# Deeper staging rings for the bilinear kernel weights and the gathered embeddings, with the low-part split of the weights shared between the Vector and GpSimd engines

A Trainium2 kernel in raw Bass, reviewed for correctness before it was run.

## The reference

~~~python
import numpy as np
import jax
import jax.numpy as jnp
def _softmax(x, axis=-1):
    return jax.nn.softmax(x, axis=axis)
def _gelu(x):
    return jax.nn.gelu(x, approximate=True)
def _silu(x):
    return jax.nn.silu(x)
def _sigmoid(x):
    return jax.nn.sigmoid(x)
def _layernorm(x, axis=-1, eps=1e-05):
    m = jnp.mean(x, axis=axis, keepdims=True)
    v = jnp.var(x, axis=axis, keepdims=True)
    return (x - m) / jnp.sqrt(v + eps)
def _scatter_add(tgt, idx, src, axis=0):
    return tgt.at[idx].add(src)
def _segment_sum(src, seg, n):
    return jax.ops.segment_sum(src, seg, n)
kernel_name = 'mk_dlrm_tower_d1_rec_r8_5de726'
def setup_inputs(seed: int=0):
    np.random.seed(seed)
    _w = jnp.asarray
    def _rec_inputs():
        import jax
        import jax.numpy as jnp
        _tk = jax.random.key(seed)
        dense_ctx = jax.random.normal(jax.random.fold_in(_tk, 190), (1024, 16), jnp.float32)
        ids = jnp.stack([jax.random.randint(jax.random.fold_in(_tk, 200 + f), (1024,), 0, v, jnp.int32) for f, v in enumerate([125000, 125000, 12500, 1250, 1000, 1000, 12500, 1000, 1250, 1250, 125000, 12500, 1250, 1000, 12500, 1250, 1250, 1250, 1000, 1250, 1250, 1250, 1250, 1000, 1000, 1000, 1250, 12500, 12500, 1250, 12500, 1250])], axis=1)
        tbl_0 = 0.05 * jax.random.normal(jax.random.fold_in(_tk, 500 + 0), (125000, 64), jnp.float32)
        tbl_1 = 0.05 * jax.random.normal(jax.random.fold_in(_tk, 500 + 1), (125000, 64), jnp.float32)
        tbl_2 = 0.05 * jax.random.normal(jax.random.fold_in(_tk, 500 + 2), (12500, 64), jnp.float32)
        tbl_3 = 0.05 * jax.random.normal(jax.random.fold_in(_tk, 500 + 3), (1250, 64), jnp.float32)
        tbl_4 = 0.05 * jax.random.normal(jax.random.fold_in(_tk, 500 + 4), (1000, 64), jnp.float32)
        tbl_5 = 0.05 * jax.random.normal(jax.random.fold_in(_tk, 500 + 5), (1000, 64), jnp.float32)
        tbl_6 = 0.05 * jax.random.normal(jax.random.fold_in(_tk, 500 + 6), (12500, 64), jnp.float32)
        tbl_7 = 0.05 * jax.random.normal(jax.random.fold_in(_tk, 500 + 7), (1000, 64), jnp.float32)
        tbl_8 = 0.05 * jax.random.normal(jax.random.fold_in(_tk, 500 + 8), (1250, 64), jnp.float32)
        tbl_9 = 0.05 * jax.random.normal(jax.random.fold_in(_tk, 500 + 9), (1250, 64), jnp.float32)
        tbl_10 = 0.05 * jax.random.normal(jax.random.fold_in(_tk, 500 + 10), (125000, 64), jnp.float32)
        tbl_11 = 0.05 * jax.random.normal(jax.random.fold_in(_tk, 500 + 11), (12500, 64), jnp.float32)
        tbl_12 = 0.05 * jax.random.normal(jax.random.fold_in(_tk, 500 + 12), (1250, 64), jnp.float32)
        tbl_13 = 0.05 * jax.random.normal(jax.random.fold_in(_tk, 500 + 13), (1000, 64), jnp.float32)
        tbl_14 = 0.05 * jax.random.normal(jax.random.fold_in(_tk, 500 + 14), (12500, 64), jnp.float32)
        tbl_15 = 0.05 * jax.random.normal(jax.random.fold_in(_tk, 500 + 15), (1250, 64), jnp.float32)
        tbl_16 = 0.05 * jax.random.normal(jax.random.fold_in(_tk, 500 + 16), (1250, 64), jnp.float32)
        tbl_17 = 0.05 * jax.random.normal(jax.random.fold_in(_tk, 500 + 17), (1250, 64), jnp.float32)
        tbl_18 = 0.05 * jax.random.normal(jax.random.fold_in(_tk, 500 + 18), (1000, 64), jnp.float32)
        tbl_19 = 0.05 * jax.random.normal(jax.random.fold_in(_tk, 500 + 19), (1250, 64), jnp.float32)
        tbl_20 = 0.05 * jax.random.normal(jax.random.fold_in(_tk, 500 + 20), (1250, 64), jnp.float32)
        tbl_21 = 0.05 * jax.random.normal(jax.random.fold_in(_tk, 500 + 21), (1250, 64), jnp.float32)
        tbl_22 = 0.05 * jax.random.normal(jax.random.fold_in(_tk, 500 + 22), (1250, 64), jnp.float32)
        tbl_23 = 0.05 * jax.random.normal(jax.random.fold_in(_tk, 500 + 23), (1000, 64), jnp.float32)
        tbl_24 = 0.05 * jax.random.normal(jax.random.fold_in(_tk, 500 + 24), (1000, 64), jnp.float32)
        tbl_25 = 0.05 * jax.random.normal(jax.random.fold_in(_tk, 500 + 25), (1000, 64), jnp.float32)
        tbl_26 = 0.05 * jax.random.normal(jax.random.fold_in(_tk, 500 + 26), (1250, 64), jnp.float32)
        tbl_27 = 0.05 * jax.random.normal(jax.random.fold_in(_tk, 500 + 27), (12500, 64), jnp.float32)
        tbl_28 = 0.05 * jax.random.normal(jax.random.fold_in(_tk, 500 + 28), (12500, 64), jnp.float32)
        tbl_29 = 0.05 * jax.random.normal(jax.random.fold_in(_tk, 500 + 29), (1250, 64), jnp.float32)
        tbl_30 = 0.05 * jax.random.normal(jax.random.fold_in(_tk, 500 + 30), (12500, 64), jnp.float32)
        tbl_31 = 0.05 * jax.random.normal(jax.random.fold_in(_tk, 500 + 31), (1250, 64), jnp.float32)
        _rk = jax.random.fold_in(_tk, 7)
        W_top1 = 0.0441942 * jax.random.normal(jax.random.fold_in(_tk, 801), (512, 512), jnp.float32)
        W_top2 = 0.0441942 * jax.random.normal(jax.random.fold_in(_tk, 802), (512, 256), jnp.float32)
        W_top3 = 0.0625 * jax.random.normal(jax.random.fold_in(_tk, 803), (256, 1), jnp.float32)
        b_top1 = jnp.zeros((512,), jnp.float32)
        b_top2 = jnp.zeros((256,), jnp.float32)
        return (dense_ctx, ids, tbl_0, tbl_1, tbl_2, tbl_3, tbl_4, tbl_5, tbl_6, tbl_7, tbl_8, tbl_9, tbl_10, tbl_11, tbl_12, tbl_13, tbl_14, tbl_15, tbl_16, tbl_17, tbl_18, tbl_19, tbl_20, tbl_21, tbl_22, tbl_23, tbl_24, tbl_25, tbl_26, tbl_27, tbl_28, tbl_29, tbl_30, tbl_31, W_top1, b_top1, W_top2, b_top2, W_top3)
    dense_ctx, ids, tbl_0, tbl_1, tbl_2, tbl_3, tbl_4, tbl_5, tbl_6, tbl_7, tbl_8, tbl_9, tbl_10, tbl_11, tbl_12, tbl_13, tbl_14, tbl_15, tbl_16, tbl_17, tbl_18, tbl_19, tbl_20, tbl_21, tbl_22, tbl_23, tbl_24, tbl_25, tbl_26, tbl_27, tbl_28, tbl_29, tbl_30, tbl_31, W_top1, b_top1, W_top2, b_top2, W_top3 = _rec_inputs()
    def _L0_rec_setup():
        import jax, jax.numpy as jnp
        import numpy as np
        B = 256
        NUM_FIELDS = 32
        EMBED = 64
        P = NUM_FIELDS * (NUM_FIELDS - 1) // 2
        _ROW, _COL = np.triu_indices(NUM_FIELDS, k=1)
        ROW_IDX = jnp.asarray(_ROW, dtype=jnp.int32)
        COL_IDX = jnp.asarray(_COL, dtype=jnp.int32)
        key = jax.random.key(seed)
        k1, k2 = jax.random.split(key)
        emb_inputs = jax.random.normal(k1, (B, NUM_FIELDS, EMBED), dtype=jnp.float32)
        fan_in = P * EMBED
        fan_out = EMBED
        std = float(np.sqrt(2.0 / (fan_in + fan_out)))
        kernel = jax.random.normal(k2, (EMBED, P, EMBED), dtype=jnp.float32) * std
        return {'emb_inputs': emb_inputs, 'kernel': kernel}
    _L0_rec_all = _L0_rec_setup()
    _L0_rec_in = {k: v for k, v in _L0_rec_all.items() if k in ('kernel',)}
    del _L0_rec_all
    return {'dense_ctx': dense_ctx, 'ids': ids, 'tbl_0': tbl_0, 'tbl_1': tbl_1, 'tbl_2': tbl_2, 'tbl_3': tbl_3, 'tbl_4': tbl_4, 'tbl_5': tbl_5, 'tbl_6': tbl_6, 'tbl_7': tbl_7, 'tbl_8': tbl_8, 'tbl_9': tbl_9, 'tbl_10': tbl_10, 'tbl_11': tbl_11, 'tbl_12': tbl_12, 'tbl_13': tbl_13, 'tbl_14': tbl_14, 'tbl_15': tbl_15, 'tbl_16': tbl_16, 'tbl_17': tbl_17, 'tbl_18': tbl_18, 'tbl_19': tbl_19, 'tbl_20': tbl_20, 'tbl_21': tbl_21, 'tbl_22': tbl_22, 'tbl_23': tbl_23, 'tbl_24': tbl_24, 'tbl_25': tbl_25, 'tbl_26': tbl_26, 'tbl_27': tbl_27, 'tbl_28': tbl_28, 'tbl_29': tbl_29, 'tbl_30': tbl_30, 'tbl_31': tbl_31, 'W_top1': W_top1, 'b_top1': b_top1, 'W_top2': W_top2, 'b_top2': b_top2, 'W_top3': W_top3, 'L0_rec_kernel': _L0_rec_in['kernel']}
def reference(dense_ctx, ids, tbl_0, tbl_1, tbl_2, tbl_3, tbl_4, tbl_5, tbl_6, tbl_7, tbl_8, tbl_9, tbl_10, tbl_11, tbl_12, tbl_13, tbl_14, tbl_15, tbl_16, tbl_17, tbl_18, tbl_19, tbl_20, tbl_21, tbl_22, tbl_23, tbl_24, tbl_25, tbl_26, tbl_27, tbl_28, tbl_29, tbl_30, tbl_31, W_top1, b_top1, W_top2, b_top2, W_top3, L0_rec_kernel):
    import jax
    import jax.numpy as jnp
    def _L0_rec_ref(emb_inputs, kernel):
        import jax, jax.numpy as jnp
        import numpy as np
        B = 256
        NUM_FIELDS = 32
        EMBED = 64
        P = NUM_FIELDS * (NUM_FIELDS - 1) // 2
        _ROW, _COL = np.triu_indices(NUM_FIELDS, k=1)
        ROW_IDX = jnp.asarray(_ROW, dtype=jnp.int32)
        COL_IDX = jnp.asarray(_COL, dtype=jnp.int32)
        p = emb_inputs[:, ROW_IDX]
        q = emb_inputs[:, COL_IDX]
        return jnp.einsum('bne,hne,bnh->bn', p, kernel, q)
    e = jnp.stack([tbl_0[ids[:, 0]], tbl_1[ids[:, 1]], tbl_2[ids[:, 2]], tbl_3[ids[:, 3]], tbl_4[ids[:, 4]], tbl_5[ids[:, 5]], tbl_6[ids[:, 6]], tbl_7[ids[:, 7]], tbl_8[ids[:, 8]], tbl_9[ids[:, 9]], tbl_10[ids[:, 10]], tbl_11[ids[:, 11]], tbl_12[ids[:, 12]], tbl_13[ids[:, 13]], tbl_14[ids[:, 14]], tbl_15[ids[:, 15]], tbl_16[ids[:, 16]], tbl_17[ids[:, 17]], tbl_18[ids[:, 18]], tbl_19[ids[:, 19]], tbl_20[ids[:, 20]], tbl_21[ids[:, 21]], tbl_22[ids[:, 22]], tbl_23[ids[:, 23]], tbl_24[ids[:, 24]], tbl_25[ids[:, 25]], tbl_26[ids[:, 26]], tbl_27[ids[:, 27]], tbl_28[ids[:, 28]], tbl_29[ids[:, 29]], tbl_30[ids[:, 30]], tbl_31[ids[:, 31]]], axis=1)
    z = _L0_rec_ref(e, L0_rec_kernel)
    z = z.reshape(z.shape[0], -1)
    h = jnp.concatenate([z, dense_ctx], axis=1)
    h = jnp.maximum(h @ W_top1 + b_top1, 0.0)
    h = jnp.maximum(h @ W_top2 + b_top2, 0.0)
    y = h @ W_top3
    return y
_drawn_inputs = setup_inputs
def setup_inputs(seed=0):
    import zlib
    import numpy as np
    out = dict(_drawn_inputs(seed))
    spreads = {'b_top1': (0.0, 0.1), 'b_top2': (0.0, 0.1)}
    factors = {'tbl_0': 8.0,
     'tbl_1': 8.0,
     'tbl_2': 8.0,
     'tbl_3': 8.0,
     'tbl_4': 8.0,
     'tbl_5': 8.0,
     'tbl_6': 8.0,
     'tbl_7': 8.0,
     'tbl_8': 8.0,
     'tbl_9': 8.0,
     'tbl_10': 8.0,
     'tbl_11': 8.0,
     'tbl_12': 8.0,
     'tbl_13': 8.0,
     'tbl_14': 8.0,
     'tbl_15': 8.0,
     'tbl_16': 8.0,
     'tbl_17': 8.0,
     'tbl_18': 8.0,
     'tbl_19': 8.0,
     'tbl_20': 8.0,
     'tbl_21': 8.0,
     'tbl_22': 8.0,
     'tbl_23': 8.0,
     'tbl_24': 8.0,
     'tbl_25': 8.0,
     'tbl_26': 8.0,
     'tbl_27': 8.0,
     'tbl_28': 8.0,
     'tbl_29': 8.0,
     'tbl_30': 8.0,
     'tbl_31': 8.0,
     'L0_rec_kernel': 8.0}
    for name, (base, spread) in spreads.items():
        noise = np.random.default_rng([zlib.crc32(name.encode()), seed]).standard_normal(out[name].shape)
        drawn = base * np.exp(spread * noise) if base else spread * noise
        out[name] = jnp.asarray(drawn.astype(out[name].dtype))
    for name, factor in factors.items():
        out[name] = (out[name] * factor).astype(out[name].dtype)
    return out
~~~

## The kernel before

This version passed the check below.

~~~python
from contextlib import ExitStack
import numpy as np
import concourse.bass as bass
from concourse import mybir
F32 = mybir.dt.float32
F32R = mybir.dt.float32r
I32 = mybir.dt.int32
ALU = mybir.AluOpType
ACT = mybir.ActivationFunctionType
P = 128
BATCH, FIELDS, EMBED, DENSE = 1024, 32, 64, 16
HIDDEN1, HIDDEN2 = 512, 256
HALVES = 2
HB = BATCH // HALVES
SUBS = HB // P
TILES = BATCH // P
COUPLES = FIELDS // 2
BLOCKS = [(j, m) for j in range(1, FIELDS) for m in range((j + 1) // 2)]
NBLK = len(BLOCKS)
QUAD = 4
QUADS = NBLK // QUAD
DUOS = NBLK // 2
GROUP_QUADS = P // (2 * QUAD)
GROUPS = QUADS // GROUP_QUADS
CHUNK_QUADS = 4
CHUNKS = QUADS // CHUNK_QUADS
MT1, MT2 = HIDDEN1 // P, HIDDEN2 // P
K_RING, S_RING, E_RING, G_RING, Y_RING = 3, 4, 3, 3, 4
def pair_index(i, j):
    return i * (2 * FIELDS - i - 1) // 2 + j - i - 1
def z_row(q, s):
    g, r = divmod(q, GROUP_QUADS * QUAD)
    return g, 32 * (r % QUAD) + 2 * (r // QUAD) + s
LONE = [q for q, (j, m) in enumerate(BLOCKS) if 2 * m + 1 == j]
FIRST_BLOCK = [next(q for q, (j, _) in enumerate(BLOCKS) if j // 2 == m) for m in range(COUPLES)]
END_BLOCK = FIRST_BLOCK[1:] + [NBLK]
def couple_quad(h, m):
    need = h * QUADS + FIRST_BLOCK[m] // QUAD
    ahead = 0 if h == 0 and m < 6 else 2
    return max(need - ahead, 0)
COUPLES_AT = [[] for _ in range(HALVES * QUADS)]
for _h in range(HALVES):
    for _m in range(COUPLES):
        COUPLES_AT[couple_quad(_h, _m)].append((_h, _m))
HEAD_AT = {QUADS + 3 + n: ("l1", n) for n in range(MT1)}
HEAD_AT |= {QUADS + 3 + MT1 + 2 + n: ("l2", n) for n in range(MT2)}
HEAD_AT[QUADS + 3 + MT1 + 2 + MT2 + 2] = ("l3", 0)
HEAD_STEPS = MT1 + MT2 + 1
def interaction_tower(nc, ids, tables, dense_rows, k_blocks, w1, b1, w2, b2, w3, ident, selector, y):
    ctx = ExitStack()
    with ctx:
        def sb(name, shape, dt=F32):
            return ctx.enter_context(nc.sbuf_tensor(name, shape, dt))
        def pb(name, shape):
            return ctx.enter_context(nc.psum_tensor(name, shape, F32))
        def sem(name):
            return ctx.enter_context(nc.semaphore(name))
        ids_sb = sb("ids_sb", [P, TILES, FIELDS], I32)
        ident_sb = sb("ident_sb", [P, P])
        sel_sb = sb("sel_sb", [P, GROUP_QUADS, 32])
        b1_sb = sb("b1_sb", [P, MT1])
        b2_sb = sb("b2_sb", [P, MT2])
        w1_sb = sb("w1_sb", [P, GROUPS, HIDDEN1])
        w2_sb = sb("w2_sb", [P, MT1, HIDDEN2])
        w3_sb = sb("w3_sb", [P, MT2])
        gathered = sb("gathered", [P, G_RING, SUBS, P])
        k_raw = sb("k_raw", [P, K_RING, CHUNK_QUADS, QUAD * P])
        k_hi = sb("k_hi", [P, S_RING, QUAD * P], F32R)
        k_lo = sb("k_lo", [P, S_RING, QUAD * P], F32R)
        emb = sb("emb", [P, HALVES, COUPLES, HB])
        split = sb("split", [P, E_RING, 2, HB], F32R)
        prod = sb("prod", [P, Y_RING, 2 * HB])
        z_sb = sb("z_sb", [P, GROUPS, HB])
        h1_sb = sb("h1_sb", [P, MT1, HB])
        h2_sb = sb("h2_sb", [P, MT2, HB])
        y_sb = sb("y_sb", [P, TILES])
        bil = [pb(f"bil{i}", [P, 2 * HB]) for i in range(2)]
        z_ps = [pb(f"z_ps{i}", [P, HB]) for i in range(2)]
        couple_ps = pb("couple_ps", [P, HB])
        head_ps = pb("head_ps", [P, HB])
        ids_loaded = sem("ids_loaded")
        consts_loaded = sem("consts_loaded")
        head_loaded = sem("head_loaded")
        couple_gathered = [sem(f"couple_gathered{i}") for i in range(G_RING)]
        k_loaded = [sem(f"k_loaded{i}") for i in range(K_RING)]
        couple_transposed = sem("couple_transposed")
        emb_kept = sem("emb_kept")
        emb_lo = sem("emb_lo")
        k_hi_ready = sem("k_hi_ready")
        k_lo_ready = sem("k_lo_ready")
        block_done = sem("block_done")
        duo_multiplied = sem("duo_multiplied")
        quad_reduced = sem("quad_reduced")
        z_copied = sem("z_copied")
        dense_placed = [sem(f"dense_placed{g}") for g in range(GROUPS)]
        head_done = sem("head_done")
        head_kept = sem("head_kept")
        y_stored = sem("y_stored")
        def rows_placed(h, g):
            return 16 * (h + 1) * sum(z_row(q, 1)[0] == g for q in LONE)
        block = ctx.enter_context(nc.Block())
        @block.sync
        def _(sp):
            sp.dma_start(ids_sb[:, :, :], ids.rearrange("(p t) f -> p t f", p=P)).then_inc(ids_loaded, 16)
            def load_chunk(n):
                if n >= K_RING:
                    sp.wait_ge(k_hi_ready, (n - K_RING + 1) * CHUNK_QUADS)
                    sp.wait_ge(k_lo_ready, (n - K_RING + 1) * CHUNK_QUADS)
                c = n % CHUNKS
                src = k_blocks[:, c * CHUNK_QUADS * QUAD * P:(c + 1) * CHUNK_QUADS * QUAD * P]
                for d in range(2):
                    dst = k_raw[d * EMBED:(d + 1) * EMBED, n % K_RING, :, :].rearrange("p q n -> p (q n)")
                    sp.dma_start(dst, src).then_inc(k_loaded[n % K_RING], 16)
            def place_dense(group):
                h, g = divmod(group, GROUPS)
                sp.wait_ge(z_copied, group + 1)
                for f, q in enumerate(LONE):
                    zg, row = z_row(q, 1)
                    if zg == g:
                        sp.dma_start(z_sb[row:row + 1, g, :], dense_rows[f:f + 1, h * HB:(h + 1) * HB])\
                          .then_inc(dense_placed[g], 16)
            load_chunk(0)
            sp.dma_start(ident_sb[:, :], ident).then_inc(consts_loaded, 16)
            sp.dma_start(sel_sb[:, :, :], selector.rearrange("p (k c) -> p k c", c=32)).then_inc(consts_loaded, 16)
            load_chunk(1)
            load_chunk(2)
            sp.dma_start(w1_sb[:, :, :], w1.rearrange("(g p) n -> p g n", p=P)).then_inc(head_loaded, 16)
            sp.dma_start(w2_sb[:, :, :], w2.rearrange("(g p) n -> p g n", p=P)).then_inc(head_loaded, 16)
            sp.dma_start(w3_sb[:, :], w3).then_inc(head_loaded, 16)
            sp.dma_start(b1_sb[:, :], b1).then_inc(head_loaded, 16)
            sp.dma_start(b2_sb[:, :], b2).then_inc(head_loaded, 16)
            for n in range(K_RING, HALVES * CHUNKS):
                group, left = divmod(n - 3, GROUP_QUADS // CHUNK_QUADS)
                if left == 0 and group >= 1:
                    place_dense(group - 1)
                load_chunk(n)
            place_dense(HALVES * GROUPS - 1)
            sp.wait_ge(head_kept, HALVES * HEAD_STEPS)
            sp.dma_start(y.rearrange("(p t) o -> p (t o)", p=P), y_sb[:, :]).then_inc(y_stored, 16)
            sp.wait_ge(y_stored, 16)
        @block.gpsimd
        def _(pool):
            pool.wait_ge(ids_loaded, 16)
            for h in range(HALVES):
                for m in range(COUPLES):
                    n = h * COUPLES + m
                    if n >= G_RING:
                        pool.wait_ge(couple_transposed, n - G_RING + 1)
                    for s in range(2):
                        for t in range(SUBS):
                            f = 2 * m + s
                            pool.indirect_dma_start(
                                gathered[:, n % G_RING, t, s * EMBED:(s + 1) * EMBED], None, tables[f],
                                bass.IndirectOffsetOnAxis(ap=ids_sb[:, h * SUBS + t, f:f + 1], axis=0),
                            ).then_inc(couple_gathered[n % G_RING], 16)
        @block.scalar
        def _(act):
            def split_hi(q):
                chunk = q // CHUNK_QUADS
                act.wait_ge(k_loaded[chunk % K_RING], 32 * (chunk // K_RING + 1))
                if q >= S_RING:
                    act.wait_ge(block_done, QUAD * (q - S_RING + 1))
                act.activation(k_hi[:, q % S_RING, :], k_raw[:, chunk % K_RING, q % CHUNK_QUADS, :], ACT.Copy)\
                   .then_inc(k_hi_ready, 1)
            def keep_couple(h, m):
                n = h * COUPLES + m
                act.wait_ge(couple_transposed, n + 1)
                if n >= E_RING:
                    ph, pm = divmod(n - E_RING, COUPLES)
                    act.wait_ge(block_done, ph * NBLK + END_BLOCK[pm])
                act.activation(emb[:, h, m, :], couple_ps[:, :], ACT.Copy)
                if m > 0:
                    act.activation(split[0:EMBED, n % E_RING, 0, :], couple_ps[0:EMBED, :], ACT.Copy)
                act.activation(split[EMBED:P, n % E_RING, 1, :], couple_ps[EMBED:P, :], ACT.Copy).then_inc(emb_kept, 1)
            def copy_z(group):
                act.wait_ge(quad_reduced, (group + 1) * GROUP_QUADS)
                if group >= GROUPS:
                    act.wait_ge(head_done, (group // GROUPS - 1) * HEAD_STEPS + MT1)
                act.activation(z_sb[:, group % GROUPS, :], z_ps[group % 2][:, :], ACT.Copy).then_inc(z_copied, 1)
            def keep_head(h, kind, n, bank):
                step = {"l1": n, "l2": MT1 + n, "l3": MT1 + MT2}[kind]
                act.wait_ge(head_done, h * HEAD_STEPS + step + 1)
                if kind == "l1":
                    act.activation(h1_sb[:, n, :], bank, ACT.Relu, bias=b1_sb[:, n:n + 1]).then_inc(head_kept, 1)
                elif kind == "l2":
                    act.activation(h2_sb[:, n, :], bank, ACT.Relu, bias=b2_sb[:, n:n + 1]).then_inc(head_kept, 1)
                else:
                    act.activation(y_sb[:, h * SUBS:(h + 1) * SUBS], bank[:, 0:SUBS], ACT.Copy).then_inc(head_kept, 1)
            act.wait_ge(head_loaded, 16 * 5)
            split_hi(0)
            split_hi(1)
            for q in range(HALVES * QUADS):
                for h, m in COUPLES_AT[q]:
                    keep_couple(h, m)
                if q + 2 < HALVES * QUADS:
                    split_hi(q + 2)
                if q and q % GROUP_QUADS == 0:
                    copy_z(q // GROUP_QUADS - 1)
                if q in HEAD_AT:
                    keep_head(0, *HEAD_AT[q], head_ps[:, :])
            copy_z(HALVES * GROUPS - 1)
            for n in range(MT1):
                keep_head(HALVES - 1, "l1", n, bil[n // 2][:, n % 2 * HB:(n % 2 + 1) * HB])
            for n in range(MT2):
                keep_head(HALVES - 1, "l2", n, z_ps[n][:, :])
            keep_head(HALVES - 1, "l3", 0, head_ps[:, :])
        @block.vector
        def _(dve):
            def split_lo(q):
                chunk = q // CHUNK_QUADS
                dve.wait_ge(k_hi_ready, q + 1)
                dve.tensor_tensor(k_lo[:, q % S_RING, :], k_raw[:, chunk % K_RING, q % CHUNK_QUADS, :],
                                  k_hi[:, q % S_RING, :].bitcast(F32), ALU.subtract).then_inc(k_lo_ready, 1)
            def split_couple(h, m):
                n = h * COUPLES + m
                dve.wait_ge(emb_kept, n + 1)
                if m > 0:
                    dve.tensor_tensor(split[EMBED:P, n % E_RING, 0, :], emb[0:EMBED, h, m, :],
                                      split[0:EMBED, n % E_RING, 0, :].bitcast(F32), ALU.subtract)
                dve.tensor_tensor(split[0:EMBED, n % E_RING, 1, :], emb[EMBED:P, h, m, :],
                                  split[EMBED:P, n % E_RING, 1, :].bitcast(F32), ALU.subtract).then_inc(emb_lo, 1)
            def multiply(d):
                h, first = divmod(2 * d, NBLK)
                ma, mb = BLOCKS[first][1], BLOCKS[first + 1][1]
                dve.wait_ge(block_done, 2 * d + 2)
                if d >= Y_RING:
                    dve.wait_ge(quad_reduced, (d - Y_RING) // 2 + 1)
                dve.wait_ge(emb_kept, h * COUPLES + max(BLOCKS[first][0], BLOCKS[first + 1][0]) // 2 + 1)
                out = prod[:, d % Y_RING, :]
                if mb > ma:
                    dve.tensor_tensor(out.rearrange("p (b n) -> p b n", b=2),
                                      bil[d % 2][:, :].rearrange("p (b n) -> p b n", b=2),
                                      emb[:, h, ma:mb + 1:mb - ma, :], ALU.mult).then_inc(duo_multiplied, 1)
                else:
                    dve.tensor_tensor(out[:, 0:HB], bil[d % 2][:, 0:HB], emb[:, h, ma, :], ALU.mult)
                    dve.tensor_tensor(out[:, HB:2 * HB], bil[d % 2][:, HB:2 * HB], emb[:, h, mb, :], ALU.mult)\
                       .then_inc(duo_multiplied, 1)
            split_lo(0)
            for q in range(HALVES * QUADS):
                for h, m in COUPLES_AT[q]:
                    split_couple(h, m)
                multiply(2 * q)
                if q + 1 < HALVES * QUADS:
                    split_lo(q + 1)
                multiply(2 * q + 1)
        @block.tensor
        def _(pe):
            def transpose_couple(h, m):
                n = h * COUPLES + m
                pe.wait_ge(couple_gathered[n % G_RING], 16 * 2 * SUBS * (n // G_RING + 1))
                if n:
                    pe.wait_ge(emb_kept, n)
                for t in range(SUBS):
                    last = pe.transpose(couple_ps[:, t * P:(t + 1) * P], gathered[:, n % G_RING, t, :], ident_sb[:, :])
                last.then_inc(couple_transposed, 1)
            def bilinear(b):
                h, q = divmod(b, NBLK)
                j, _ = BLOCKS[q]
                n = h * COUPLES + j // 2
                quad, at = divmod(b, QUAD)
                if at == 0:
                    pe.wait_ge(k_lo_ready, quad + 1)
                if q == 0 or BLOCKS[q - 1][0] // 2 != j // 2:
                    pe.wait_ge(emb_lo, n + 1)
                if b % 2 == 0 and b >= 4:
                    pe.wait_ge(duo_multiplied, b // 2 - 1)
                out = bil[b // 2 % 2][:, b % 2 * HB:(b % 2 + 1) * HB]
                moving = split[:, n % E_RING, j % 2, :]
                cols = slice(at * P, (at + 1) * P)
                pe.matmul(out, k_hi[:, quad % S_RING, cols], moving, start=True, stop=False)
                pe.matmul(out, k_lo[:, quad % S_RING, cols], moving, start=False, stop=True).then_inc(block_done, 1)
            def reduce_quad(q):
                group, k = divmod(q, GROUP_QUADS)
                pe.wait_ge(duo_multiplied, 2 * q + 2)
                if k == 0 and group >= 2:
                    pe.wait_ge(z_copied, group - 1)
                for c in range(QUAD):
                    d = 2 * q + c // 2
                    last = pe.matmul(z_ps[group % 2][32 * c:32 * (c + 1), :], sel_sb[:, k, :],
                                     prod[:, d % Y_RING, c % 2 * HB:(c % 2 + 1) * HB],
                                     start=k == 0, stop=k == GROUP_QUADS - 1, tile_position=(0, 32 * c))
                last.then_inc(quad_reduced, 1)
            def head(h, kind, n, bank):
                before = h * HEAD_STEPS
                if kind == "l1":
                    if h == 0:
                        pe.wait_ge(head_kept, before + n)
                    for g in range(GROUPS):
                        pe.wait_ge(z_copied, h * GROUPS + g + 1)
                        pe.wait_ge(dense_placed[g], rows_placed(h, g))
                        last = pe.matmul(bank, w1_sb[:, g, n * P:(n + 1) * P], z_sb[:, g, :],
                                         start=g == 0, stop=g == GROUPS - 1)
                elif kind == "l2":
                    pe.wait_ge(head_kept, before + MT1 + (n if h == 0 else 0))
                    for g in range(MT1):
                        last = pe.matmul(bank, w2_sb[:, g, n * P:(n + 1) * P], h1_sb[:, g, :],
                                         start=g == 0, stop=g == MT1 - 1)
                else:
                    pe.wait_ge(head_kept, before + MT1 + MT2)
                    for t in range(SUBS):
                        for g in range(MT2):
                            last = pe.matmul(bank[:, t:t + 1], h2_sb[:, g, t * P:(t + 1) * P], w3_sb[:, g:g + 1],
                                             start=g == 0, stop=g == MT2 - 1)
                last.then_inc(head_done, 1)
            pe.wait_ge(consts_loaded, 32)
            for q in range(HALVES * QUADS):
                for h, m in COUPLES_AT[q]:
                    transpose_couple(h, m)
                for b in range(QUAD * q, QUAD * (q + 1)):
                    bilinear(b)
                if q:
                    reduce_quad(q - 1)
                if q in HEAD_AT:
                    head(0, *HEAD_AT[q], head_ps[:, :])
            reduce_quad(HALVES * QUADS - 1)
            pe.wait_ge(duo_multiplied, HALVES * DUOS)
            for n in range(MT1):
                head(HALVES - 1, "l1", n, bil[n // 2][:, n % 2 * HB:(n % 2 + 1) * HB])
            for n in range(MT2):
                head(HALVES - 1, "l2", n, z_ps[n][:, :])
            head(HALVES - 1, "l3", 0, head_ps[:, :])
def kernel(**inputs):
    import concourse.bacc as bacc
    from concourse.bass_utils import run_bass_kernel_spmd
    get = {k: np.asarray(v) for k, v in inputs.items()}
    k = get["L0_rec_kernel"]
    k_blocks = np.zeros((EMBED, NBLK, 2, EMBED), k.dtype)
    for q, (j, m) in enumerate(BLOCKS):
        for s in range(2):
            if 2 * m + s < j:
                k_blocks[:, q, s] = k[:, pair_index(2 * m + s, j)]
    order = np.zeros((GROUPS, P), np.int64)
    for q, (j, m) in enumerate(BLOCKS):
        for s in range(2):
            i = 2 * m + s
            order[z_row(q, s)] = pair_index(i, j) if i < j else FIELDS * (FIELDS - 1) // 2 + LONE.index(q)
    selector = np.zeros((P, GROUP_QUADS, 32), np.float32)
    for n in range(GROUP_QUADS):
        for s in range(2):
            selector[s * EMBED:(s + 1) * EMBED, n, 2 * n + s] = 1.0
    dense = get["dense_ctx"].reshape(P, TILES, DENSE).transpose(2, 1, 0).reshape(DENSE, BATCH)
    arrays = {
        "ids": get["ids"],
        "dense_rows": dense,
        "k_blocks": k_blocks.reshape(EMBED, -1),
        "w1": get["W_top1"][order.ravel()],
        "b1": get["b_top1"].reshape(MT1, P).T,
        "w2": get["W_top2"],
        "b2": get["b_top2"].reshape(MT2, P).T,
        "w3": get["W_top3"].reshape(MT2, P).T,
        "ident": np.eye(P, dtype=np.float32),
        "selector": selector.reshape(P, -1),
    }
    arrays |= {f"tbl_{f}": get[f"tbl_{f}"] for f in range(FIELDS)}
    arrays = {f"in_{name}": np.ascontiguousarray(a) for name, a in arrays.items()}
    nc = bacc.Bacc("TRN2", target_bir_lowering=False, num_devices=1)
    aps = {name[3:]: nc.dram_tensor(name, a.shape, mybir.dt.from_np(a.dtype), kind="ExternalInput").ap()
           for name, a in arrays.items()}
    y = nc.dram_tensor("out_y", (BATCH, 1), F32, kind="ExternalOutput").ap()
    tables = [aps.pop(f"tbl_{f}") for f in range(FIELDS)]
    interaction_tower(nc, tables=tables, y=y, **aps)
    r = run_bass_kernel_spmd(nc, [arrays], core_ids=[0])
    return r.results[0]["out_y"]
~~~

## The change

The change takes load off the Vector engine and gives the pipeline more slack. The subtraction that makes `k_lo` is divided between Vector and GpSimd by a fixed schedule, `lo_by_pool`, with one semaphore per producer. The high and low splits now run three and two quads ahead over rings of six slots. Gathers use a ring of eight couples and are interleaved with the GpSimd splits at the quads where their slots come free.

~~~diff
--- before.py
+++ after.py
@@ -24,9 +24,10 @@
 GROUPS = QUADS // GROUP_QUADS
 CHUNK_QUADS = 4
 CHUNKS = QUADS // CHUNK_QUADS
 MT1, MT2 = HIDDEN1 // P, HIDDEN2 // P
-K_RING, S_RING, E_RING, G_RING, Y_RING = 3, 4, 3, 3, 4
+K_RING, S_RING, E_RING, G_RING, Y_RING = 3, 6, 3, 8, 4
+HI_AHEAD, LO_AHEAD = 3, 2
 def pair_index(i, j):
     return i * (2 * FIELDS - i - 1) // 2 + j - i - 1
 def z_row(q, s):
     g, r = divmod(q, GROUP_QUADS * QUAD)
@@ -41,8 +42,16 @@
 COUPLES_AT = [[] for _ in range(HALVES * QUADS)]
 for _h in range(HALVES):
     for _m in range(COUPLES):
         COUPLES_AT[couple_quad(_h, _m)].append((_h, _m))
+def lo_by_pool(q):
+    h, n = divmod(q, QUADS)
+    return n >= 26 and n % 2 == 0 if h == 0 else n >= 24
+def lo_count(q, pool):
+    return sum(lo_by_pool(n) == pool for n in range(q + 1))
+def gather_quad(n):
+    return couple_quad(*divmod(n - G_RING, COUPLES)) + 1 if n >= G_RING else 0
+GATHERS_AT = [[n for n in range(HALVES * COUPLES) if gather_quad(n) == q] for q in range(HALVES * QUADS)]
 HEAD_AT = {QUADS + 3 + n: ("l1", n) for n in range(MT1)}
 HEAD_AT |= {QUADS + 3 + MT1 + 2 + n: ("l2", n) for n in range(MT2)}
 HEAD_AT[QUADS + 3 + MT1 + 2 + MT2 + 2] = ("l3", 0)
 HEAD_STEPS = MT1 + MT2 + 1
@@ -86,9 +95,10 @@
         couple_transposed = sem("couple_transposed")
         emb_kept = sem("emb_kept")
         emb_lo = sem("emb_lo")
         k_hi_ready = sem("k_hi_ready")
-        k_lo_ready = sem("k_lo_ready")
+        k_lo_by_dve = sem("k_lo_by_dve")
+        k_lo_by_pool = sem("k_lo_by_pool")
         block_done = sem("block_done")
         duo_multiplied = sem("duo_multiplied")
         quad_reduced = sem("quad_reduced")
         z_copied = sem("z_copied")
@@ -97,16 +107,24 @@
         head_kept = sem("head_kept")
         y_stored = sem("y_stored")
         def rows_placed(h, g):
             return 16 * (h + 1) * sum(z_row(q, 1)[0] == g for q in LONE)
+        def wait_lo(engine, q):
+            if lo_by_pool(q):
+                engine.wait_ge(k_lo_by_pool, lo_count(q, True))
+            else:
+                engine.wait_ge(k_lo_by_dve, lo_count(q, False))
         block = ctx.enter_context(nc.Block())
         @block.sync
         def _(sp):
             sp.dma_start(ids_sb[:, :, :], ids.rearrange("(p t) f -> p t f", p=P)).then_inc(ids_loaded, 16)
             def load_chunk(n):
                 if n >= K_RING:
-                    sp.wait_ge(k_hi_ready, (n - K_RING + 1) * CHUNK_QUADS)
-                    sp.wait_ge(k_lo_ready, (n - K_RING + 1) * CHUNK_QUADS)
+                    last = (n - K_RING + 1) * CHUNK_QUADS - 1
+                    sp.wait_ge(k_hi_ready, last + 1)
+                    sp.wait_ge(k_lo_by_dve, lo_count(last, False))
+                    if lo_count(last, True):
+                        sp.wait_ge(k_lo_by_pool, lo_count(last, True))
                 c = n % CHUNKS
                 src = k_blocks[:, c * CHUNK_QUADS * QUAD * P:(c + 1) * CHUNK_QUADS * QUAD * P]
                 for d in range(2):
                     dst = k_raw[d * EMBED:(d + 1) * EMBED, n % K_RING, :, :].rearrange("p q n -> p (q n)")
@@ -139,21 +157,30 @@
             sp.dma_start(y.rearrange("(p t) o -> p (t o)", p=P), y_sb[:, :]).then_inc(y_stored, 16)
             sp.wait_ge(y_stored, 16)
         @block.gpsimd
         def _(pool):
+            def gather_couple(n):
+                h, m = divmod(n, COUPLES)
+                if n >= G_RING:
+                    pool.wait_ge(couple_transposed, n - G_RING + 1)
+                for s in range(2):
+                    for t in range(SUBS):
+                        f = 2 * m + s
+                        pool.indirect_dma_start(
+                            gathered[:, n % G_RING, t, s * EMBED:(s + 1) * EMBED], None, tables[f],
+                            bass.IndirectOffsetOnAxis(ap=ids_sb[:, h * SUBS + t, f:f + 1], axis=0),
+                        ).then_inc(couple_gathered[n % G_RING], 16)
+            def split_lo(q):
+                chunk = q // CHUNK_QUADS
+                pool.wait_ge(k_hi_ready, q + 1)
+                pool.tensor_tensor(k_lo[:, q % S_RING, :], k_raw[:, chunk % K_RING, q % CHUNK_QUADS, :],
+                                   k_hi[:, q % S_RING, :].bitcast(F32), ALU.subtract).then_inc(k_lo_by_pool, 1)
             pool.wait_ge(ids_loaded, 16)
-            for h in range(HALVES):
-                for m in range(COUPLES):
-                    n = h * COUPLES + m
-                    if n >= G_RING:
-                        pool.wait_ge(couple_transposed, n - G_RING + 1)
-                    for s in range(2):
-                        for t in range(SUBS):
-                            f = 2 * m + s
-                            pool.indirect_dma_start(
-                                gathered[:, n % G_RING, t, s * EMBED:(s + 1) * EMBED], None, tables[f],
-                                bass.IndirectOffsetOnAxis(ap=ids_sb[:, h * SUBS + t, f:f + 1], axis=0),
-                            ).then_inc(couple_gathered[n % G_RING], 16)
+            for q in range(HALVES * QUADS):
+                for n in GATHERS_AT[q]:
+                    gather_couple(n)
+                if q + LO_AHEAD < HALVES * QUADS and lo_by_pool(q + LO_AHEAD):
+                    split_lo(q + LO_AHEAD)
         @block.scalar
         def _(act):
             def split_hi(q):
                 chunk = q // CHUNK_QUADS
@@ -186,15 +213,15 @@
                     act.activation(h2_sb[:, n, :], bank, ACT.Relu, bias=b2_sb[:, n:n + 1]).then_inc(head_kept, 1)
                 else:
                     act.activation(y_sb[:, h * SUBS:(h + 1) * SUBS], bank[:, 0:SUBS], ACT.Copy).then_inc(head_kept, 1)
             act.wait_ge(head_loaded, 16 * 5)
-            split_hi(0)
-            split_hi(1)
+            for q in range(HI_AHEAD):
+                split_hi(q)
             for q in range(HALVES * QUADS):
                 for h, m in COUPLES_AT[q]:
                     keep_couple(h, m)
-                if q + 2 < HALVES * QUADS:
-                    split_hi(q + 2)
+                if q + HI_AHEAD < HALVES * QUADS:
+                    split_hi(q + HI_AHEAD)
                 if q and q % GROUP_QUADS == 0:
                     copy_z(q // GROUP_QUADS - 1)
                 if q in HEAD_AT:
                     keep_head(0, *HEAD_AT[q], head_ps[:, :])
@@ -209,9 +236,9 @@
             def split_lo(q):
                 chunk = q // CHUNK_QUADS
                 dve.wait_ge(k_hi_ready, q + 1)
                 dve.tensor_tensor(k_lo[:, q % S_RING, :], k_raw[:, chunk % K_RING, q % CHUNK_QUADS, :],
-                                  k_hi[:, q % S_RING, :].bitcast(F32), ALU.subtract).then_inc(k_lo_ready, 1)
+                                  k_hi[:, q % S_RING, :].bitcast(F32), ALU.subtract).then_inc(k_lo_by_dve, 1)
             def split_couple(h, m):
                 n = h * COUPLES + m
                 dve.wait_ge(emb_kept, n + 1)
                 if m > 0:
@@ -234,15 +261,16 @@
                 else:
                     dve.tensor_tensor(out[:, 0:HB], bil[d % 2][:, 0:HB], emb[:, h, ma, :], ALU.mult)
                     dve.tensor_tensor(out[:, HB:2 * HB], bil[d % 2][:, HB:2 * HB], emb[:, h, mb, :], ALU.mult)\
                        .then_inc(duo_multiplied, 1)
-            split_lo(0)
+            for q in range(LO_AHEAD):
+                split_lo(q)
             for q in range(HALVES * QUADS):
                 for h, m in COUPLES_AT[q]:
                     split_couple(h, m)
                 multiply(2 * q)
-                if q + 1 < HALVES * QUADS:
-                    split_lo(q + 1)
+                if q + LO_AHEAD < HALVES * QUADS and not lo_by_pool(q + LO_AHEAD):
+                    split_lo(q + LO_AHEAD)
                 multiply(2 * q + 1)
         @block.tensor
         def _(pe):
             def transpose_couple(h, m):
@@ -258,9 +286,9 @@
                 j, _ = BLOCKS[q]
                 n = h * COUPLES + j // 2
                 quad, at = divmod(b, QUAD)
                 if at == 0:
-                    pe.wait_ge(k_lo_ready, quad + 1)
+                    wait_lo(pe, quad)
                 if q == 0 or BLOCKS[q - 1][0] // 2 != j // 2:
                     pe.wait_ge(emb_lo, n + 1)
                 if b % 2 == 0 and b >= 4:
                     pe.wait_ge(duo_multiplied, b // 2 - 1)
~~~

## The check

The check is the build for the chip, then a run in the instruction-level simulator with its race detector on. The run must end, and the outputs must be finite and agree with the reference within bounds. The ways it can end:

A. it passes
B. a data race: two accesses to the same memory (SBUF, PSUM or DRAM) that nothing orders, a PSUM bank conflict among them
C. a semaphore race: a wait that different increments can meet, or an increment or clear that is not ordered with a wait and can change what the wait sees
D. deadlock or hang: instructions wait on each other for ever, whether the build finds the cycle, the simulator stops, or the run times out
E. NaN or inf turns up in an output or on the way
F. wrong values: finite, but they differ from the reference by more than the check allows
G. a read of memory that was never written or still holds another tile's data, or an access out of bounds
H. the build refuses the kernel: no space, an operand or instruction that the hardware rules do not allow, or a check of the builder such as low-precision accumulation
I. the chip stops the program with an error

## The review, before the run

The sizes are NBLK = 256, QUADS = 64, 128 quads in all and 32 couples.

**Producers and counts of `k_lo`.** `lo_by_pool` parses as `(n >= 26 and n % 2 == 0) if h == 0 else n >= 24`. GpSimd therefore takes 26, 28, …, 62 (19 quads) and 88…127 (40 quads), and Vector takes the other 69. Vector starts with 0 and 1, then issues q+2 at trip q if it is not GpSimd's. GpSimd uses the complementary test. Every quad is split once, in ascending order on its engine. Each semaphore has a single in-order incrementer, so `lo_count(q, …)` identifies exactly one increment.

**Reuse of `k_hi` and `k_lo` slots (q % 6).** ACT's `split_hi(q)` waits `block_done >= 4*(q-5)`, so PE has finished quad q-6. PE reached that quad only through `wait_lo(pe, q-6)`, whichever engine made it. Both split engines wait `k_hi_ready >= q+1`, so a cross-engine rewrite of a `k_lo` slot is ordered by PE, then ACT, then the writer. At ACT trip i the wait is `4*(i-2)`, looser than the old `4*(i-1)`.

**`k_raw` refill.** `load_chunk(n)` waits for ACT, Vector and, when the count is nonzero, GpSimd, through `last = (n-K_RING+1)*CHUNK_QUADS - 1`. At last = 27 that is 27 Vector splits and 1 GpSimd split. All three readers are covered.

**Ordering that `k_lo_ready` used to give by accident.** PE's wait on it also proved earlier Vector work finished, and that is now weaker. The other Vector-to-PE dependences have their own waits:
- `split` uses `emb_lo`.
- `bil` uses `duo_multiplied >= b // 2 - 1`.
- `prod` uses `duo_multiplied` and `quad_reduced`.
- The final reuse of `bil` uses `HALVES * DUOS`.
- ACT's rewrite of `split` uses `END_BLOCK` through `block_done`, whose blocks already waited on `emb_lo`.

**Gathers.** `couple_quad` for the first half is 0,0,1,2,4,6,7,10,14,18,23,28,34,40,47,54. Second-half couples begin at 62,62,63,64. `gather_quad` for n = 8…31 gives 1,1,2,3,5,7,8,11,15,19,24,…,63,63,64,65,67,69,72,75. The sequence never falls and every value is below 128, so all 32 couples are gathered once, in order. A slot is rewritten after `couple_transposed >= n-7`. PE waits for `128*(n//8+1)`, the full sum of eight DMAs of 16 per use, so no partial sum can satisfy it.

**Deadlock.**
- At trip g GpSimd needs a transpose from PE trip g-1, and its next split serves quad g+2.
- Its split at trip g needs `split_hi(g+2)`, issued at ACT trip g-1.
- Couple n is gathered well before its transpose: couple 8 at 1 against 14, couple 16 at 15 against 62, couple 24 at 63 against 78.
- The tight point is trip 63. ACT's `keep_couple(1,2)` needs `block_done >= 256` while Vector waits on `emb_kept`. Blocks 252 to 255 need at most `duo_multiplied >= 126`, which Vector trip 62 supplies. `k_lo` 63 was made at Vector trip 61.
- SP's `place_dense(g-1)` precedes chunk 4g+3. ACT reaches `copy_z(g-1)` after `split_hi(16g+3)`, which needs only chunk 4g.

**Space.** `gathered` is 16384 B per partition and `k_hi` and `k_lo` are 12288 B each. The total is about 196160 B. The Trainium skill's SBUF page gives roughly 208 KiB usable, or 212992 B. PSUM is unchanged at 4+2+1+1 = 8 banks. There are about 31 semaphores.

**Engine legality and numerics.** GpSimd touches only SBUF here, and its three operands have the same 128 partitions and 512 columns. The subtraction and the F32R output dtype match the Vector form that already passed, so the values should match. The shared SBUF port costs time, not correctness.

**Least trusted place.** `pool.tensor_tensor` writing an F32R tile is new on this engine. No line of the earlier version proves that the build accepts it or that the result is rounded alike. The second weak place is up to 64 indirect DMAs outstanding at the start, against 24 before.

A 88%, B 2%, C 1%, D 2%, E 0.5%, F 1%, G 0.5%, H 4.5%, I 0.5%.
Forecast: A.

## The result

The version passed the check.

## Why

No earlier try and no run with a part left out is shown. The passing run decides the result, and the reasons below come from reading the code. The slips described were not run.

**Two producers of `k_lo`.** `lo_by_pool` gives GpSimd quads 26, 28, …, 62 and 88 to 127, which is 59. Vector takes the other 69.
- Each engine splits its quads in ascending order and increments only its own semaphore, `k_lo_by_dve` or `k_lo_by_pool`. The value `lo_count(q, …)` in `wait_lo` therefore marks the split of quad q and no other.
- Had PE kept `quad + 1` against Vector's semaphore alone, quad 26 would wait for 27. Vector's 27th increment is quad 27, so `k_lo` 26 would be read unordered.
- Quad 27 would then need 28 increments. The 28th is quad 29, which Vector issues after `multiply(54)`. That multiply waits for `block_done` 110, and PE cannot reach 110 before starting quad 27. The kernel would hang.

**Slot reuse over six slots.** `act.wait_ge(block_done, QUAD * (q - S_RING + 1))` shows that PE has finished quad q-6 before `k_hi` is rewritten. Both split engines wait on `k_hi_ready` for q+1, so the same proof covers `k_lo`. This holds even where slot q-6 was written by the other engine.

**Refill of `k_raw`.** Chunk 9 reuses the slot of quads 24 to 27, and `last` is 27. SP waits for 28 high splits, 27 Vector splits and one GpSimd split. Without the line `sp.wait_ge(k_lo_by_pool, lo_count(last, True))`, nothing would order GpSimd's read of quad 26 before the DMA.

**Gathers and splits on one queue.** `gather_quad` places a gather one trip after PE transposes the slot's previous couple, so GpSimd at trip g needs PE no further than trip g-1. Its split there serves quad g+2.
- Suppose the old loop had issued every gather first and the splits afterwards. Couple 19 would wait for couple 11's transpose, which PE does in trip 28.
- PE would be waiting at quad 26 for a split that stands behind that gather on GpSimd. The two would wait for each other.

**Couple boundary.** At trip 63 ACT waits for `block_done` 256 before keeping couple (1,2).
- Blocks 252 to 255 need at most `duo_multiplied` 126, which Vector supplies in trip 62.
- `k_lo` 63 comes from Vector trip 61.
- Nothing they need lies behind ACT's wait.

**Gather counts.** Eight DMAs of 16 give 128 per use. The next use of a slot is issued only after the couple was transposed, so increments of two uses cannot mix.

**Space and legality.** SBUF use is 196160 B per partition. The passing build accepted this, together with `pool.tensor_tensor` writing an F32R tile.

The evidence does not settle whether GpSimd rounds to F32R with the same bits as Vector. It shows only that the outputs stay within bounds. It also says nothing about whether the change made the kernel faster.

## On a chip

The simulator pass leaves open how a chip handles up to 64 indirect DMAs issued at the start; the Trainium skill's page on debugging hangs lists too many descriptors for the Pool queue's SBUF carveout as a cause of hangs, and nothing shown counts them against that space. The skill's SBUF page says that Vector instructions with two SBUF inputs and GpSimd instructions that read SBUF exclude one another on a shared port, so the new splits and Vector's own may block each other in time. No chip run is shown.

## The review in hindsight

The review forecast the result correctly. The deciding step was "Each semaphore has a single in-order incrementer, so `lo_count(q, …)` identifies exactly one increment", joined to the check that the two engines' schedules are complements. That closed both the race and the hang that a wrong count would bring at PE's wait for `k_lo`; the refill of `k_raw` and the order of GpSimd's queue were closed in their own paragraphs.

It then closed the less visible risk. The old `k_lo_ready` wait also proved that earlier Vector work had finished, and the review named the separate wait that covers each such dependence. The chain at trip 63 and the order of `gather_quad` were worked out with real numbers.

Its least trusted place, the F32R output on GpSimd, could not be closed from the code shown. It was rightly left as a small chance of a build refusal. The run shows that the build accepts it and that the values stay within bounds.

## What to carry to other kernels

When one producer is divided between two engines, give each its own semaphore and recompute every wait from that engine's share, the refill of the source buffer included. Ask what else the old single wait proved about the producer's earlier work, and find the line that now proves it. Where an engine's queue mixes jobs for different consumers, check that no job waits on progress that depends on a later job in the same queue.
